# State-space mixer, residual with layer norms, and top-4 mixture of experts

A Trainium2 kernel in raw Bass, and a series of changes to it. Each change is traced through the code, then its result is given.

The first phase walks eight batches of four 128-token chunks in the interleaved sequence `ORDER`, with the next batch's projections (`s`) and step sizes (`p`) placed among the current batch's chunk work (`a`, `b`, `v`, `r`, `n`, `t`). The tensor engine projects, transposes and accumulates in PSUM banks such as `p_seg`, `p_misc`, `p_y` and `p_state`; the scalar engine copies, scales and exponentiates, while the vector and GpSimd engines do the elementwise work and the normalisations. Buffers such as `am`, `xs`, `decay` and `ce` have two copies chosen by `q % 2`, and `a_dt`, `dt` and `xbc` have two chosen by `par`. Within this phase the order between engines comes from named semaphores that completed instructions increment, and the waits in the walk compare them with values built from `b`, `q` and `j = b * QS + q`. Later phases route the tokens, run the routed and shared experts with split high and low weights, and normalise the result.

## The inputs

The reference program's inputs, by name, type and shape:

~~~text
L0_attn_u: float32 [8, 512, 256]
L0_attn_W_in: float32 [256, 1156]
L0_attn_conv_w: float32 [640, 4]
L0_attn_conv_b: float32 [640]
L0_attn_dt_bias: float32 [4]
L0_attn_A_log: float32 [4]
L0_attn_D: float32 [4]
L0_attn_norm_w: float32 [512]
L0_attn_W_out: float32 [512, 256]
L0_ffn_router_w: float32 [16, 256]
L0_ffn_w_gate: float32 [16, 256, 176]
L0_ffn_w_up: float32 [16, 256, 176]
L0_ffn_w_down: float32 [16, 176, 256]
L0_ffn_sh_gate: float32 [256, 704]
L0_ffn_sh_up: float32 [256, 704]
L0_ffn_sh_down: float32 [704, 256]
L0_ffn_sh_gate_w: float32 [256, 1]
~~~

## The kernel

This version passes the check below. Parts that the changes do not touch are left out, as marked.

~~~python
import numpy as np
import concourse.bass as bass
from concourse import mybir
from contextlib import ExitStack
BATCH, SEQ, D_MODEL = 8, 512, 256
TOKENS = BATCH * SEQ
HEADS, HEAD_DIM, STATE = 4, 128, 64
D_INNER = HEADS * HEAD_DIM
TAPS = 4
EXPERTS, TOP_K, I_MOE, I_SHARED = 16, 4, 176, 704
LN_EPS = 1e-5
P = 128
KD = D_MODEL // P
CHUNK = 128
QS = SEQ // CHUNK
TILES = TOKENS // P
GATES = EXPERTS + 1
PARTS = 3
XBC_TILES = (D_INNER + 2 * STATE) // P
W_IN_COLS = 2 * D_INNER + 2 * STATE + HEADS
DT_COL = W_IN_COLS - HEADS
ROUTED_CHUNKS = EXPERTS * I_MOE // P
SHARED_CHUNKS = -(-I_SHARED // P)
CHUNKS = ROUTED_CHUNKS + SHARED_CHUNKS
GROUP = 2
GROUPS = CHUNKS // GROUP
W_COLS = KD * P * 2 + D_MODEL
G_OFF, U_OFF, D_OFF = 0, KD * P, 2 * KD * P
def sandwich_kernel(nc, u, w_in, w_out, small_d,
                    gates_w, moe_w, ident_d, causal_d, later_d, index_d, spread_d, out):
    F32, F32R, BF16, U32 = mybir.dt.float32, mybir.dt.float32r, mybir.dt.bfloat16, mybir.dt.uint32
    ALU, ACT, AX = mybir.AluOpType, mybir.ActivationFunctionType, mybir.AxisListType
    whole = ExitStack()
    sems = {}
    def sem(name):
        if name not in sems:
            sems[name] = whole.enter_context(nc.semaphore(name))
        return sems[name]
    def hold(engine):
        engine.sem_inc(sem("held"), 1)
    def f32(ap):
        return ap.bitcast(F32)
    with whole:
        x1_dram = nc.dram_tensor("x1_scratch", (TILES, P, D_MODEL), F32, kind="Internal").ap()
        def alloc(stack, name, shape, dt=F32):
            return stack.enter_context(nc.sbuf_tensor(name, shape, dt))
# ... lines 47 to 52 left out
        with ExitStack() as st:
# ... lines 54 to 122 left out
            def bank(name, dt=F32):
                return st.enter_context(nc.psum_tensor(name, [P, 512], dt))
# ... lines 125 to 127 left out
            CB, BT = slice(0, P), slice(P, P + STATE)
            DTT = slice(192, 192 + QS * HEADS)
            ORDER = ["s0", "a0", "a1", "b0", "p", "a2", "b1", "v0", "a3", "r0", "b2", "n0", "v1",
                     "la", "r1", "t0", "b3", "lb", "n1", "v2", "r2", "t1", "lc", "n2", "v3", "t2",
                     "r3", "s1", "n3", "t3"]
            def late(b, first):
                return isinstance(b, int) and b >= first
            def base(b):
                return b * 10 + 7 - late(b, BATCH - 1)
            def use_s(b, n):
                if isinstance(b, int) and b == 0:
                    return n // 2 + 3
                if n < NT // 2:
                    return b * 10 - 2 + n // 2
                return b * 10 - 3 - late(b, BATCH - 1) + (6 + (n - 3) // 2 if n % 2 else 8 + (n - 4) // 2)
            def use_v(b, q):
                return base(b) + q + 1 + 3 * (not late(b, BATCH - 1)) + (q == 3 and not late(b, BATCH - 2))
            def use_t(b, q):
                return (base(b) + q + 1 + 2 * (not late(b, BATCH - 1)) + (q >= 2 and not late(b, BATCH - 2))
                        + 3 * (q == 3 and not late(b, BATCH - 1)))
            def use_l(b, k):
                return b + 1 if isinstance(b, int) and b < 2 else b * 10 - 6 - 2 * k
            def before(b, q):
                return b * QS + max(q - 1, 0)
# ... lines 152 to 174 left out
            CONV_ORDER = [HEADS, *range(HEADS)]
            TILE_ORDER = [("dt", 0), ("x", HEADS)]
            for m in range(HEADS):
                TILE_ORDER += [("x", m), ("z", m)]
            NT = len(TILE_ORDER)
            def tiles(half):
                return list(enumerate(TILE_ORDER))[half * NT // 2:(half + 1) * NT // 2]
            with nc.Block() as block:
# ... lines 183 to 185 left out
                    def x_load(b):
                        sp.wait_ge(sem("x_normed"), b)
                        sp.dma_start(x_in[:], u_tiles(b)).then_inc(sem("x_loaded"), 16)
                    u4 = u.rearrange("b (q p) d -> b p q d", p=P)
                    def u_tiles(b):
                        return u4[b] if isinstance(b, int) else u4[bass.ds(b, 1)].rearrange("a p q d -> (a p) q d")
# ... lines 192 to 199 left out
                    def tile_of(ap, j):
                        return ap[j] if isinstance(j, int) else ap[bass.ds(j, 1)].rearrange("a p d -> (a p) d")
                    def v(b, par, q):
                        j = b * QS + q
                        sp.wait_ge(sem(f"x1_done{q % 2}"), b * 2 + q // 2)
                        sp.dma_start(x_res[q % 2][:], tile_of(x_tiles, j)).then_inc(sem(f"res_loaded{q % 2}"), 16)
                    def r(b, par, q):
                        j = b * QS + q
                        sp.wait_ge(sem(f"x1_done{q % 2}"), b * 2 + q // 2 + 1)
                        sp.dma_start(tile_of(x1_dram, j), x1[q % 2][:]).then_inc(sem(f"x1_stored{q % 2}"), 16)
                    def la(b):
                        if isinstance(b, int) and b == 0:
                            return
                        x_load(b)
# ... lines 214 to 217 left out
                def _(pool):
# ... lines 219 to 221 left out
                    def la(b):
                        pool.wait_ge(sem("ve0_done"), b + 1)
                        nc.gpsimd.tensor_tensor(rs0[:], ve0[:], exponent[:], ALU.pow).then_inc(sem("rs0_done"), 1)
                    def a(b, par, q):
                        j, c = b * QS + q, q % 2
                        if q < QS - 1:
                            pool.wait_ge(sem("xs_done"), j + 1)
                            pool.wait_ge(sem("decay_done"), j + 1)
                            pool.wait_ge(sem("state_filled"), b * 3 + q)
                            nc.gpsimd.tensor_tensor(xw[:], xs[c][:], decay[c][:, :, P - 1:P].to_broadcast([P, HEADS, P]), ALU.mult).then_inc(sem("xw_done"), 1)
                        if q:
                            pool.wait_ge(sem("ce_done"), j + 1)
                            nc.gpsimd.tensor_tensor(ce[c][:], ce[c][:], c_act[par][:, q * P:(q + 1) * P].unsqueeze(1).to_broadcast([P, 2, P]), ALU.mult).then_inc(sem("ce_c_done"), 1)
                        pool.wait_ge(sem("silu_done"), (b + 1) * XBC_TILES)
                        pool.wait_ge(sem("y_sum_done"), before(b, q))
                        nc.gpsimd.tensor_tensor(xd[c][:], xbc[par][:, 0:HEADS, q * P:(q + 1) * P], d_row.unsqueeze(2).to_broadcast([P, HEADS, P]), ALU.mult).then_inc(sem("xd_done"), 1)
                    def bb(b, par, q):
                        j, c = b * QS + q, q % 2
                        if 0 < q < QS - 1:
                            pool.wait_ge(sem("state_done"), b * 3 + q)
                            pool.wait_ge(sem("carry_done"), b + 1)
                            nc.gpsimd.tensor_tensor(state_dec[:], state[:], carry[par][:, q * 2:(q + 1) * 2].unsqueeze(2).to_broadcast([P, 2, P]), ALU.mult).then_inc(sem("state_dec_done"), 1)
                        pool.wait_ge(sem("yg_hi_done"), j + 1)
                        pool.wait_ge(sem("yg_done"), j + 1)
                        pool.wait_ge(sem("v_filled"), before(b, q))
                        nc.gpsimd.tensor_tensor(yg_lo[c][:], yg[:], f32(yg_hi[c][:]), ALU.subtract).then_inc(sem("yg_lo_done"), 1)
                        pool.wait_ge(sem("ysq_done"), j + 1)
                        nc.gpsimd.tensor_tensor(sq_pair[:], ysq[:, 0:2, :], ysq[:, 2:4, :], ALU.add).then_inc(sem("sq_pair_done"), 1)
                        pool.wait_ge(sem("sq_pair_done"), j + 1)
                        nc.gpsimd.tensor_tensor(sq_sum[c][:], sq_pair[:, 0, :], sq_pair[:, 1, :], ALU.add).then_inc(sem("sq_sum_done"), 1)
                    def v(b, par, q):
                        pool.wait_ge(sem("ve1_done"), b * QS + q + 1)
                        nc.gpsimd.tensor_tensor(rs1[:], ve1[:], exponent[:, 0:1], ALU.pow).then_inc(sem("rs1_done"), 1)
                    def r(b, par, q):
                        pool.wait_ge(sem("ve2_done"), b * QS + q + 1)
                        nc.gpsimd.tensor_tensor(rs2[:], ve2[:], exponent[:, 0:1], ALU.pow).then_inc(sem("rs2_done"), 1)
                    walk({**nothing, "la": la, "a": a, "b": bb, "v": v, "r": r}, pool.Fori)
                @block.scalar
                def _(act):
                    act.wait_ge(sem("consts_loaded"), 16 * 5)
                    act.wait_ge(sem("win_loaded"), 16)
                    nc.scalar.activation(win_hi[:], win_raw, ACT.Copy).then_inc(sem("win_hi_done"), 1)
                    nc.scalar.activation(rw_hi[:], rw_raw[:], ACT.Copy).then_inc(sem("rw_hi_done"), 1)
                    nc.scalar.activation(aneg_row[:], alog_row, ACT.Exp).then_inc(sem("a_exp"), 1)
                    act.wait_ge(sem("wo_loaded"), 16)
# ... lines 267 to 269 left out
                    act.wait_ge(sem("wo_scaled_done"), 1)
                    nc.scalar.activation(wo_hi[:], wo_scaled, ACT.Copy).then_inc(sem("wo_hi_done"), 1)
                    def lc(b):
                        for k in range(KD):
                            act.wait_ge(sem("xt_filled"), b * 2 + k + 1)
                            nc.scalar.activation(xt_hi[:, k, bass.ds(b * SEQ, SEQ)], pa[k][:], ACT.Copy).then_inc(sem("xt_hi_done"), 1)
                    def silu(b, par, o):
                        m = CONV_ORDER[o]
# ... lines 278 to 281 left out
                        else:
                            nc.scalar.activation(xbc[par][0:STATE, m, :], src[0:STATE, :], ACT.Silu)
                            nc.scalar.activation(c_act[par][0:STATE, :], src[STATE:P, :], ACT.Silu)
                            nc.scalar.activation(c_act[par][STATE:P, :], src[STATE:P, :], ACT.Silu).then_inc(sem("silu_done"), 1)
                    def s(b, par, half):
                        if half == 0:
                            if not isinstance(b, int) or b > 1:
                                act.wait_ge(sem("y_filled"), (b - 1) * QS)
                                act.wait_ge(sem("yg_done"), (b - 1) * QS)
                            else:
                                act.wait_ge(sem("wo_lo_done"), 1)
                                act.wait_ge(sem("win_lo_done"), 1)
                        for n, (kind, m) in tiles(half):
                            act.wait_ge(sem("proj_filled"), b * NT + n + 1)
                            src = pa[n % 2]
                            free = sem(f"pa{n % 2}_free")
                            if kind == "dt":
                                if not (isinstance(b, int) and b == 0):
                                    act.wait_ge(sem("dtt_filled"), b)
                                nc.scalar.activation(dt_rows[:], src[0:HEADS, :], ACT.Copy).then_inc(free, 1)
                            elif kind == "z":
                                nc.scalar.activation(gate_z[par][:, m, :], src[:], ACT.Silu).then_inc(free, 1)
                            else:
                                o = CONV_ORDER.index(m)
                                act.wait_ge(sem("conv_done"), b * XBC_TILES + max(o - 1, 0))
                                if isinstance(b, int) and b == 0 and o == 0:
                                    act.wait_ge(sem("pads_zero"), 1)
                                nc.scalar.activation(conv_in[o % 2][:, TAPS - 1:], src[:], ACT.Copy).then_inc(sem("conv_in_done"), 1)
                                act.wait_ge(sem("silu_done"), b * XBC_TILES + max(o - 1, 0))
                                nc.scalar.activation(conv_acc[o % 2][:], src[:], ACT.Identity, bias=conv_bias[:, m:m + 1], scale=conv_taps[:, m, TAPS - 1:TAPS]).then_inc(free, 1)
                                if o:
                                    silu(b, par, o - 1)
                        if half:
                            silu(b, par, XBC_TILES - 1)
                    def p(b, par):
                        if isinstance(b, int) and b == 0:
                            nc.scalar.preload_act_table_set("natural_log_exp_and_others")
                        act.wait_ge(sem("dt_nabs_done"), b + 1)
                        nc.scalar.activation(dt_e[:], dt_nabs[:], ACT.Exp).then_inc(sem("dt_e_done"), 1)
                        act.wait_ge(sem("dt_e_done"), b + 1)
                        nc.scalar.activation(dt_l[:], dt_e[:], ACT.Ln, bias=1.0).then_inc(sem("dt_l_done"), 1)
                    def a(b, par, q):
                        j, c = b * QS + q, q % 2
                        if q == 0:
                            nc.scalar.preload_act_table_set("natural_log_exp_and_others")
                        act.wait_ge(sem("a_dt_done"), b + 1)
                        act.wait_ge(sem("seg_filled"), before(b, q))
                        for h in range(HEADS):
                            nc.scalar.activation(am[c][:, h, :], later[:], ACT.Copy, scale=a_dt[par][:, q * HEADS + h:q * HEADS + h + 1])
                        nc.scalar.activation(am_all[c][:], a_dt[par][:, q * HEADS:(q + 1) * HEADS].rearrange("p (h g) -> p g h", h=2).unsqueeze(3).to_broadcast([P, 2, 2, STATE]), ACT.Copy).then_inc(sem("am_done"), 1)
                        if q == 0:
                            act.wait_ge(sem("tot_filled"), b + 1)
                            act.wait_ge(sem("state_dec_done"), b * 2)
                            nc.scalar.activation(carry[par][:], p_state[:, 0:QS * 2], ACT.Exp).then_inc(sem("carry_done"), 1)
                        act.wait_ge(sem("cb_done"), j + 1)
                        act.wait_ge(sem("state_filled"), b * 3 + (0, 0, 1, 2)[q])
                        nc.scalar.activation(b_tok[c][:], p_misc[:, BT], ACT.Copy).then_inc(sem("b_tok_done"), 1)
                        act.wait_ge(sem("xt_tok_filled"), j + 1)
                        act.wait_ge(sem("y_filled"), before(b, q))
                        act.wait_ge(sem("xw_done"), b * 3 + (0, 0, 1, 2)[q])
                        for h in range(HEADS):
                            last = nc.scalar.activation(xs[c][:, h, :], p_xt[:, h * P:(h + 1) * P], ACT.Copy, scale=dt[par][:, q * HEADS + h:q * HEADS + h + 1])
                        last.then_inc(sem("xs_done"), 1)
                        act.wait_ge(sem("seg_filled"), j + 1)
                        act.wait_ge(sem("mix_done"), before(b, q))
                        nc.scalar.activation(decay[c][:].rearrange("p h l -> p (h l)"), p_seg[:], ACT.Exp).then_inc(sem("decay_done"), 1)
                        act.wait_ge(sem("ce_c_done"), b * 3 + (0, 0, 0, 1)[q])
                        act.wait_ge(sem("y_filled"), before(b, q))
                        nc.scalar.activation(ce[c][:].rearrange("p h l -> p (h l)"), p_cum[:, 0:2 * P], ACT.Exp).then_inc(sem("ce_done"), 1)
                    def bb(b, par, q):
                        j, c = b * QS + q, q % 2
                        act.wait_ge(sem("yg_done"), j + 1)
                        act.wait_ge(sem("v_filled"), before(b, q))
                        act.wait_ge(sem("yg_lo_done"), before(b, q))
                        nc.scalar.activation(yg_hi[c][:], yg[:], ACT.Copy).then_inc(sem("yg_hi_done"), 1)
                        act.wait_ge(sem("sq_pair_done"), j)
                        nc.scalar.activation(ysq[:], yg[:], ACT.Square).then_inc(sem("ysq_done"), 1)
                    def t(b, par, q):
                        j = b * QS + q
                        act.wait_ge(sem("t2_filled"), j + 1)
                        nc.scalar.activation(xt_hi[:, :, bass.ds(j * P, P)], pa[1][:, 0:KD * P].rearrange("p (k n) -> p k n", k=KD), ACT.Copy).then_inc(sem("t2_hi_done"), 1)
                    walk({**nothing, "lc": lc, "s": s, "p": p, "a": a, "b": bb, "t": t}, act.Fori)
                @block.vector
                def _(dve):
# ... lines 366 to 368 left out
                    def setup():
                        dve.wait_ge(sem("win_hi_done"), 1)
                        nc.vector.tensor_tensor(win_lo[:], win_raw, f32(win_hi[:]), ALU.subtract).then_inc(sem("win_lo_done"), 1)
                        dve.wait_ge(sem("rw_hi_done"), 1)
                        nc.vector.tensor_tensor(rw_lo[:], rw_raw[:], f32(rw_hi[:]), ALU.subtract).then_inc(sem("rw_lo_done"), 1)
                        dve.wait_ge(sem("a_exp"), 1)
                        nc.vector.tensor_scalar(aneg_row[:], aneg_row[:], -1.0, None, ALU.mult).then_inc(sem("a_neg"), 1)
                        dve.wait_ge(sem("wo_hi_done"), 1)
                        nc.vector.tensor_tensor(wo_lo[:], wo_scaled, f32(wo_hi[:]), ALU.subtract).then_inc(sem("wo_lo_done"), 1)
                    def la(b):
# ... lines 379 to 387 left out
                        dve.wait_ge(sem("mv0_done"), b + 1)
                        nc.vector.tensor_scalar(ve0[:].unsqueeze(2), mv0[:, :, 1:2], LN_EPS, None, ALU.add).then_inc(sem("ve0_done"), 1)
                    def lb(b):
                        dve.wait_ge(sem("rs0_done"), b + 1)
                        dve.wait_ge(sem("xt_filled"), b * 2)
                        for q in range(QS):
                            last = nc.vector.tensor_scalar(x_norm[:, q, :], x_in[:, q, :], mv0[:, q, 0:1], rs0[:, q:q + 1], ALU.subtract, ALU.mult)
                        last.then_inc(sem("x_normed"), 1)
                    def lc(b):
                        for k in range(KD):
                            dve.wait_ge(sem("xt_hi_done"), b * 2 + k + 1)
                            part = bass.ds(b * SEQ, SEQ)
                            nc.vector.tensor_tensor(xt_lo[:, k, part], pa[k][:], f32(xt_hi[:, k, part]), ALU.subtract).then_inc(sem(f"pa{k}_free"), 1)
                        if isinstance(b, int) and b == 1:
                            setup()
                    def s(b, par, half):
                        for slot, (kind, m) in tiles(half):
                            if kind != "x":
                                continue
                            o = CONV_ORDER.index(m)
                            dve.wait_ge(sem("conv_in_done"), b * XBC_TILES + o + 1)
                            dve.wait_ge(sem(f"pa{slot % 2}_free"), use_s(b, slot))
                            for k in range(TAPS - 1):
                                last = nc.vector.scalar_tensor_tensor(conv_acc[o % 2][:], conv_in[o % 2][:, k:k + SEQ], conv_taps[:, m, k:k + 1], conv_acc[o % 2][:], ALU.mult, ALU.add)
                                if k < TAPS - 2:
                                    last.then_inc(sem("tap_done"), 1)
                                    dve.wait_ge(sem("tap_done"), (b * XBC_TILES + o) * (TAPS - 2) + k + 1)
                            last.then_inc(sem("conv_done"), 1)
                        if half:
                            return
                        dve.wait_ge(sem("dtt_filled"), b + 1)
                        nc.vector.tensor_tensor(dt_y[:].rearrange("p (q h) -> p q h", h=HEADS), p_misc[:, DTT].rearrange("p (q h) -> p q h", h=HEADS), dtb_row.unsqueeze(1).to_broadcast([P, QS, HEADS]), ALU.add).then_inc(sem("dt_y_done"), 1)
                        dve.wait_ge(sem("dt_y_done"), b + 1)
                        nc.vector.tensor_scalar(dt_neg[:], dt_y[:], -1.0, None, ALU.mult).then_inc(sem("dt_neg_done"), 1)
                        dve.wait_ge(sem("dt_neg_done"), b + 1)
                        nc.vector.tensor_tensor(dt_nabs[:], dt_y[:], dt_neg[:], ALU.min).then_inc(sem("dt_nabs_done"), 1)
                    def p(b, par):
                        dve.wait_ge(sem("dt_l_done"), b + 1)
                        nc.vector.scalar_tensor_tensor(dt[par][:], dt_y[:], 0.0, dt_l[:], ALU.max, ALU.add).then_inc(sem("dt_done"), 1)
                        dve.wait_ge(sem("dt_done"), b + 1)
                        nc.vector.tensor_tensor(a_dt[par][:].rearrange("p (q h) -> p q h", h=HEADS), dt[par][:].rearrange("p (q h) -> p q h", h=HEADS), aneg_row[:].unsqueeze(1).to_broadcast([P, QS, HEADS]), ALU.mult).then_inc(sem("a_dt_done"), 1)
                    def a(b, par, q):
                        j, c = b * QS + q, q % 2
                        dve.wait_ge(sem("misc_filled"), j + 1)
                        nc.vector.tensor_tensor(cb[c][:], p_misc[:, CB], causal[:], ALU.mult).then_inc(sem("cb_done"), 1)
                        dve.wait_ge(sem("cb_done"), j + 1)
                        dve.wait_ge(sem("decay_done"), j + 1)
                        dve.wait_ge(sem("y_filled"), before(b, q))
                        nc.vector.tensor_tensor(mix[c][:], decay[c][:], cb[c][:].unsqueeze(1).to_broadcast([P, HEADS, P]), ALU.mult).then_inc(sem("mix_done"), 1)
                    def bb(b, par, q):
                        j, c = b * QS + q, q % 2
                        dve.wait_ge(sem("y_filled"), j + 1)
                        if q < QS - 1:
                            dve.wait_ge(sem("state_filled"), b * 3 + q + 1)
                            if q:
                                dve.wait_ge(sem("state_dec_done"), b * 2 + q)
                                nc.vector.tensor_tensor(state[:], state_dec[:], p_state[:, 0:2 * P].rearrange("p (h l) -> p h l", h=2), ALU.add).then_inc(sem("state_done"), 1)
                            else:
                                nc.vector.tensor_copy(state[:], p_state[:, 0:2 * P].rearrange("p (h l) -> p h l", h=2)).then_inc(sem("state_done"), 1)
                        dve.wait_ge(sem("yg_done"), j)
                        dve.wait_ge(sem("xd_done"), j + 1)
                        nc.vector.tensor_tensor(y_sum[:], xd[c][:], p_y[:].rearrange("p (h l) -> p h l", h=HEADS), ALU.add).then_inc(sem("y_sum_done"), 1)
                        dve.wait_ge(sem("y_sum_done"), j + 1)
                        dve.wait_ge(sem("yg_lo_done"), j)
                        dve.wait_ge(sem("ysq_done"), j)
                        nc.vector.tensor_tensor(yg[:], y_sum[:], gate_z[par][:, :, q * P:(q + 1) * P], ALU.mult).then_inc(sem("yg_done"), 1)
                    def v(b, par, q):
                        j = b * QS + q
                        dve.wait_ge(sem("v_filled"), j + 1)
                        nc.vector.bn_stats(st1[:], pa[0][:, 0:D_MODEL]).then_inc(sem("st1_done"), 1)
                        nc.vector.tensor_scalar(sse[:], pa[0][:, D_MODEL:D_MODEL + 1], 1.0 / D_INNER, LN_EPS, ALU.mult, ALU.add).then_inc(sem("sse_done"), 1)
                        dve.wait_ge(sem("st1_done"), j + 1)
                        hold(dve)
                        nc.vector.bn_aggr(mv1[:], st1[:]).then_inc(sem("mv1_done"), 1)
                        dve.wait_ge(sem("mv1_done"), j + 1)
                        dve.wait_ge(sem("sse_done"), j + 1)
                        nc.vector.scalar_tensor_tensor(ve1[:], sse[:], LN_EPS, mv1[:, 1:2], ALU.mult, ALU.add).then_inc(sem("ve1_done"), 1)
                    def r(b, par, q):
                        j, c = b * QS + q, q % 2
                        dve.wait_ge(sem("rs1_done"), j + 1)
                        nc.vector.tensor_scalar(shifted[:], pa[0][:, 0:D_MODEL], mv1[:, 0:1], rs1[:], ALU.subtract, ALU.mult).then_inc(sem("pa0_free"), 1)
                        dve.wait_ge(sem("pa0_free"), use_v(b, q))
                        dve.wait_ge(sem(f"res_loaded{c}"), (b * 2 + q // 2) * 16 + 16)
                        dve.wait_ge(sem(f"x1_stored{c}"), (b * 2 + q // 2) * 16)
                        nc.vector.tensor_tensor(x1[c][:], x_res[c][:], shifted[:], ALU.add).then_inc(sem(f"x1_done{c}"), 1)
                        dve.wait_ge(sem(f"x1_done{c}"), b * 2 + q // 2 + 1)
                        nc.vector.bn_stats(st2[:], x1[c][:]).then_inc(sem("st2_done"), 1)
# ... lines 475 to 477 left out
                        dve.wait_ge(sem("mv2_done"), j + 1)
                        nc.vector.tensor_scalar(ve2[:], mv2[:, 1:2], LN_EPS, None, ALU.add).then_inc(sem("ve2_done"), 1)
                    def n(b, par, q):
                        j, c = b * QS + q, q % 2
                        dve.wait_ge(sem("rs2_done"), j + 1)
                        dve.wait_ge(sem("t2_filled"), j)
                        nc.vector.tensor_scalar(xn2[:], x1[c][:], mv2[:, 0:1], rs2[:], ALU.subtract, ALU.mult).then_inc(sem("xn2_done"), 1)
                    def t(b, par, q):
                        j = b * QS + q
                        dve.wait_ge(sem("t2_hi_done"), j + 1)
                        part = bass.ds(j * P, P)
                        nc.vector.tensor_tensor(xt_lo[:, :, part], pa[1][:, 0:KD * P].rearrange("p (k n) -> p k n", k=KD), f32(xt_hi[:, :, part]), ALU.subtract).then_inc(sem("pa1_free"), 1)
                    walk({**nothing, "la": la, "lb": lb, "lc": lc, "s": s, "p": p, "a": a, "b": bb, "v": v, "r": r, "n": n, "t": t}, dve.Fori)
                @block.tensor
                def _(pe):
                    pe.wait_ge(sem("consts_loaded"), 16 * 5)
                    pe.wait_ge(sem("pool_consts"), 1)
                    def three(out, lh, ll, rh, rl, start, stop):
                        nc.tensor.matmul(out, lh, rh, start=start, stop=False)
                        nc.tensor.matmul(out, lh, rl, start=False, stop=False)
                        return nc.tensor.matmul(out, ll, rh, start=False, stop=stop)
                    def lc(b):
                        pe.wait_ge(sem("x_normed"), b + 1)
                        for k in range(KD):
                            pe.wait_ge(sem(f"pa{k}_free"), use_l(b, k) - 1)
                            for q in range(QS):
                                last = nc.tensor.transpose(pa[k][:, q * P:(q + 1) * P], x_norm[:, q, k * P:(k + 1) * P], ident[:])
                            last.then_inc(sem("xt_filled"), 1)
                    def s(b, par, half):
                        if isinstance(b, int) and b == 0:
                            pe.wait_ge(sem("win_lo_done"), 1)
                        for n, (kind, m) in tiles(half):
                            pe.wait_ge(sem(f"pa{n % 2}_free"), use_s(b, n) - 1)
                            if kind == "dt":
                                c0, w = DT_COL, HEADS
                            elif kind == "z":
                                c0, w = m * P, P
                            else:
                                c0, w = D_INNER + m * P, P
                            for k in range(KD):
                                part = bass.ds(b * SEQ, SEQ)
                                last = three(pa[n % 2][0:w, :], win_hi[:, k, c0:c0 + w], win_lo[:, k, c0:c0 + w],
                                             xt_hi[:, k, part], xt_lo[:, k, part], k == 0, k == KD - 1)
                            last.then_inc(sem("proj_filled"), 1)
                        if half:
                            return
                        if not (isinstance(b, int) and b == 0):
                            pe.wait_ge(sem("cb_done"), (b - 1) * QS)
                            pe.wait_ge(sem("b_tok_done"), (b - 1) * QS)
                        hold(pe)
                        for q in range(QS):
                            last = nc.tensor.transpose(p_misc[:, 192 + q * HEADS:192 + (q + 1) * HEADS], dt_rows[:, q * P:(q + 1) * P], ident[0:HEADS, 0:HEADS])
                        last.then_inc(sem("dtt_filled"), 1)
                    def a(b, par, q):
                        j, c = b * QS + q, q % 2
                        ts = slice(q * P, (q + 1) * P)
                        if q == 0:
                            if not (isinstance(b, int) and b == BATCH - 1):
                                pe.wait_ge(sem("dt_y_done"), b + 2)
                            pe.wait_ge(sem("silu_done"), (b + 1) * XBC_TILES)
                            pe.wait_ge(sem("a_dt_done"), b + 1)
                        pe.wait_ge(sem("cb_done"), j)
                        pe.wait_ge(sem("b_tok_done"), j)
                        if q == 0:
                            pe.wait_ge(sem("state_done"), b * 3)
                            totals = a_dt[par][:].rearrange("p (q h g) -> p h q g", h=2, g=2)
                            for half in range(2):
                                last = nc.tensor.matmul(p_state[half * STATE:(half + 1) * STATE, 0:QS * 2], ones[:, 0:STATE], totals[:, half], start=True, stop=True)
                            last.then_inc(sem("tot_filled"), 1)
                        nc.tensor.matmul(p_misc[:, CB], xbc[par][0:STATE, HEADS, ts], c_act[par][0:STATE, ts], start=True, stop=True)
                        nc.tensor.transpose(p_misc[:, BT], xbc[par][0:STATE, HEADS, ts], ident[0:STATE, 0:STATE]).then_inc(sem("misc_filled"), 1)
                        pe.wait_ge(sem("xs_done"), j)
                        for h in range(HEADS):
                            last = nc.tensor.transpose(p_xt[:, h * P:(h + 1) * P], xbc[par][:, h, ts], ident[:])
                        last.then_inc(sem("xt_tok_filled"), 1)
                        pe.wait_ge(sem("am_done"), j + 1)
                        pe.wait_ge(sem("decay_done"), j)
                        pe.wait_ge(sem("ce_done"), j)
                        for h in range(HEADS):
                            nc.tensor.matmul(p_seg[:, h * P:(h + 1) * P], am[c][:, h, :], causal[:], start=True, stop=True)
                        for g in range(2):
                            last = nc.tensor.matmul(p_cum[:, g * P:(g + 1) * P], am_all[c][:, g].rearrange("p h n -> p (h n)"), causal[:], start=True, stop=True)
                        last.then_inc(sem("seg_filled"), 1)
                    def bb(b, par, q):
                        j, c = b * QS + q, q % 2
                        pe.wait_ge(sem("xs_done"), j + 1)
                        pe.wait_ge(sem("mix_done"), j + 1)
                        pe.wait_ge(sem("y_sum_done"), j)
                        if q:
                            pe.wait_ge(sem("ce_c_done"), b * 3 + q)
                            pe.wait_ge(sem("state_done"), b * 3 + q)
                        def inside(h):
                            return nc.tensor.matmul(p_y[:, h * P:(h + 1) * P], xs[c][:, h, :], mix[c][:, h, :], start=(h == 0), stop=(q == 0), skip_group_check=True)
                        def carried(h):
                            rows = slice(h // 2 * STATE, (h // 2 + 1) * STATE)
                            return nc.tensor.matmul(p_y[:, h * P:(h + 1) * P], state[rows, h % 2, :], ce[c][rows, h % 2, :], start=False, stop=True, skip_group_check=True)
                        inside(0)
                        inside(1)
                        if q:
                            carried(0)
                            carried(1).then_inc(sem("lower_rows_done"), 1)
                        inside(2)
                        last = inside(3)
                        if q:
                            pe.wait_ge(sem("lower_rows_done"), b * 3 + q)
                            carried(2)
                            last = carried(3)
                        last.then_inc(sem("y_filled"), 1)
                        if q < QS - 1:
                            pe.wait_ge(sem("xw_done"), b * 3 + q + 1)
                            pe.wait_ge(sem("b_tok_done"), j + 1)
                            pe.wait_ge(sem("state_done"), b * 3 + q)
                            if q == 0:
                                pe.wait_ge(sem("carry_done"), b + 1)
                            for half in range(2):
                                last = nc.tensor.matmul(p_state[half * STATE:(half + 1) * STATE, 0:2 * P], b_tok[c][:], xw[:, 2 * half:2 * half + 2, :].rearrange("p h l -> p (h l)"), start=True, stop=True)
                            last.then_inc(sem("state_filled"), 1)
                    def v(b, par, q):
                        j, c = b * QS + q, q % 2
                        if isinstance(b, int) and b == 0 and q == 0:
                            pe.wait_ge(sem("wo_lo_done"), 1)
                        pe.wait_ge(sem("pa0_free"), use_v(b, q) - 1)
                        pe.wait_ge(sem("sq_sum_done"), j + 1)
                        pe.wait_ge(sem("yg_lo_done"), j + 1)
# ... lines 602 to 613 left out
        with ExitStack() as st:
# ... lines 615 to 618 left out
            with ExitStack() as rt:
# ... lines 620 to 641 left out
                p_logit = [rt.enter_context(nc.psum_tensor(f"p_logit{i}", [P, 512], F32)) for i in range(2)]
                p_tok = [rt.enter_context(nc.psum_tensor(f"p_tok{i}", [P, 512], F32)) for i in range(2)]
                p_comb = [rt.enter_context(nc.psum_tensor(f"p_comb{i}", [P, 1024], BF16)) for i in range(2)]
                CT = 8
                with nc.Block() as block:
                    @block.sync
                    def _(sp):
                        for dst, src in ((index[:], index_d), (spread[:], spread_d.bitcast(BF16))):
                            sp.dma_start(dst, src).then_inc(sem("router_consts"), 16)
                    @block.scalar
                    def _(act):
                        with act.Fori(0, BATCH // 2) as p:
                            for i in range(2):
                                act.wait_ge(sem(f"logit_filled{i}"), p + 1)
                                act.wait_ge(sem(f"logit_turned{i}"), p)
                                nc.scalar.activation(logit_rows[i][:], p_logit[i][0:GATES, :], ACT.Copy).then_inc(sem(f"logit_rows_done{i}"), 1)
                        act.wait_ge(sem("shifted2_done"), 1)
                        nc.scalar.activation(expd[:], shifted2[:], ACT.Exp)
                        nc.scalar.activation(sg_e[:].unsqueeze(2), logits[:, :, EXPERTS:], ACT.Exp, scale=-1.0).then_inc(sem("exps_done"), 1)
                        for r in range(TILES // CT):
                            act.wait_ge(sem("comb_turned"), r + 1)
                            nc.scalar.activation(comb_t[:, r * CT * P:(r + 1) * CT * P], p_comb[r % 2][0:PARTS * GATES, :], ACT.Copy).then_inc(sem("comb_t_done"), 1)
                    @block.vector
                    def _(dve):
                        steps = [0]
                        def then(ins):
                            steps[0] += 1
                            ins.then_inc(sem("router_step"), 1)
                            dve.wait_ge(sem("router_step"), steps[0])
                        def wide(ap, n):
                            return ap.unsqueeze(2).to_broadcast([P, TILES, n])
                        nc.vector.tensor_copy(ident_b[:], ident[:]).then_inc(sem("ident_b_done"), 1)
                        with dve.Fori(0, BATCH // 2) as p:
                            for i in range(2):
# ... lines 676 to 712 left out
                    def _(pool):
                        nc.gpsimd.memset(acc[:], 0.0).then_inc(sem("acc_zero"), 1)
# ... lines 715 to 742 left out
            with ExitStack() as mo:
# ... lines 744 to 752 left out
                def mbank(name, n=512):
                    return mo.enter_context(nc.psum_tensor(name, [P, n], F32))
# ... lines 755 to 783 left out
                    def _(sp):
                        with sp.Fori(0, GROUPS) as g:
                            for c in range(GROUP):
                                sp.wait_ge(sem(f"w_ready{c}"), g)
                                sp.dma_start(raw[c][:], moe_w[bass.ds(g * GROUP + c, 1)].rearrange("a p n -> (a p) n")).then_inc(sem(f"raw_loaded{c}"), 16)
                    @block.scalar
                    def _(act):
                        def prep(g, half, uses):
                            act.wait_ge(sem(f"group_done{half}"), uses)
                            for c in range(GROUP):
                                act.wait_ge(sem(f"raw_loaded{c}"), g * 16 + 16)
                                nc.scalar.activation(w_hi[half][c][:], raw[c][:], ACT.Copy).then_inc(sem(f"w_hi_done{c}"), 1)
                        def up(g, half, t, c):
                            i = g * BATCH + t
                            act.wait_ge(sem(f"g_filled{c}"), i + 1)
                            act.wait_ge(sem(f"weighted_done{c}"), i)
                            nc.scalar.activation(silu_g[c][:], p_g[c][:], ACT.Silu).then_inc(sem(f"silu_g_done{c}"), 1)
# ... lines 801 to 812 left out
                        def prep(g, half, uses):
                            for c in range(GROUP):
                                pool.wait_ge(sem(f"w_hi_done{c}"), g + 1)
                                nc.gpsimd.tensor_tensor(w_lo[half][c][:], raw[c][:], f32(w_hi[half][c][:]), ALU.subtract).then_inc(sem(f"w_ready{c}"), 1)
# ... lines 817 to 867 left out
                            def out(q):
                                return p_out[q // 2][:, (q % 2) * D_MODEL:(q % 2 + 1) * D_MODEL]
# ... lines 870 to 893 left out
                    def _(sp):
                        with sp.Fori(0, BATCH // 2) as p:
                            for i in range(2):
                                sp.wait_ge(sem(f"final_done{i}"), p)
                                sp.dma_start(x1_in[i][:], x1_v[bass.ds(p * 2 + i, 1)].rearrange("a p q d -> (a p) q d")).then_inc(sem(f"x1_back{i}"), 16)
# ... lines 899 to 907 left out
                    def _(pool):
                        with pool.Fori(0, BATCH // 2) as p:
                            for i in range(2):
                                pool.wait_ge(sem(f"vef_done{i}"), p + 1)
                                nc.gpsimd.tensor_tensor(rsf[i][:], vef[i][:], exponent[:], ALU.pow).then_inc(sem(f"rsf_done{i}"), 1)
# ... lines 913 to 935 left out
_SHAPE_CONSTS = ("ident", "causal", "later", "index", "spread")
def _layout(inputs):
    def of(name):
        return np.asarray(inputs["L0_" + name])
# ... lines 940 to 954 left out
    spread = (np.tile(one, (PARTS, 1)).view(np.uint32) >> 16).astype(np.uint16).reshape(PARTS * GATES, CHUNKS, P)
    index = np.tile(np.arange(EXPERTS, dtype=np.float32), (P, 1))
    small = np.concatenate(
        [np.transpose(of("attn_conv_w").reshape(XBC_TILES, P, TAPS), (1, 0, 2)).reshape(P, -1),
         of("attn_conv_b").reshape(XBC_TILES, P).T, of("attn_norm_w").reshape(HEADS, P).T]
        + [np.tile(of("attn_" + n), (P, 1)) for n in ("dt_bias", "A_log", "D")], axis=1)
    return {**{"attn_" + n: of("attn_" + n) for n in ("u", "W_in", "W_out")}, "small": small, "gates": gates, "moe": moe,
            "ident": np.eye(P, dtype=np.float32), "causal": causal, "later": later, "index": index, "spread": spread}
def kernel(**inputs):
# ... lines 964 to 967 left out
    for name, a in _layout(inputs).items():
        a = np.ascontiguousarray(a)
        arrays[f"in_{name}"] = a
        args.append(nc.dram_tensor(f"in_{name}", a.shape, mybir.dt.from_np(a.dtype), kind="ExternalInput").ap())
    args.append(nc.dram_tensor("out_0", (BATCH, SEQ, D_MODEL), mybir.dt.float32, kind="ExternalOutput").ap())
# ... lines 973 to 976 left out
~~~

## The check

Each version is built for the chip and then run in the instruction-level simulator with its race detector on. The run must end, and the outputs must be finite and agree with the reference within bounds. A version can fail by a data race (a PSUM bank conflict among them), a semaphore race, a deadlock, NaN or inf, wrong values, a read of memory that it has not written, or a refusal by the build. The simulator fills memory that was never written with NaN and refuses most reads of bytes that still belong to an earlier tile.

## Change 1, to the kernel above

~~~diff
--- before.py
+++ after.py
@@ -320,6 +320,14 @@
                         nc.scalar.activation(dt_e[:], dt_nabs[:], ACT.Exp).then_inc(sem("dt_e_done"), 1)
                         act.wait_ge(sem("dt_e_done"), b + 1)
                         nc.scalar.activation(dt_l[:], dt_e[:], ACT.Ln, bias=1.0).then_inc(sem("dt_l_done"), 1)
+                        if isinstance(b, int) and b == 0:
+                            steps_ahead(0, 0, 0)
+                    def steps_ahead(b, par, q):
+                        c = q % 2
+                        act.wait_ge(sem("a_dt_done"), b + 1)
+                        for h in range(HEADS):
+                            nc.scalar.activation(am[c][:, h, :], later[:], ACT.Copy, scale=a_dt[par][:, q * HEADS + h:q * HEADS + h + 1])
+                        nc.scalar.activation(am_all[c][:], a_dt[par][:, q * HEADS:(q + 1) * HEADS].rearrange("p (h g) -> p g h", h=2).unsqueeze(3).to_broadcast([P, 2, 2, STATE]), ACT.Copy).then_inc(sem("am_done"), 1)
                     def a(b, par, q):
                         j, c = b * QS + q, q % 2
                         if q == 0:
@@ -503,6 +511,15 @@
                             for q in range(QS):
                                 last = nc.tensor.transpose(pa[k][:, q * P:(q + 1) * P], x_norm[:, q, k * P:(k + 1) * P], ident[:])
                             last.then_inc(sem("xt_filled"), 1)
+                    def turn_steps(b):
+                        pe.wait_ge(sem("pa0_free"), use_s(b, 0))
+                        if not (isinstance(b, int) and b == 0):
+                            pe.wait_ge(sem("cb_done"), (b - 1) * QS)
+                            pe.wait_ge(sem("b_tok_done"), (b - 1) * QS)
+                        hold(pe)
+                        for q in range(QS):
+                            last = nc.tensor.transpose(p_misc[:, 192 + q * HEADS:192 + (q + 1) * HEADS], dt_rows[:, q * P:(q + 1) * P], ident[0:HEADS, 0:HEADS])
+                        last.then_inc(sem("dtt_filled"), 1)
                     def s(b, par, half):
                         if isinstance(b, int) and b == 0:
                             pe.wait_ge(sem("win_lo_done"), 1)
~~~

The change makes the scalar `p` of batch 0 call a new `steps_ahead`, which fills `am[0]` and `am_all[0]` and increments `am_done`, and defines an uncalled `turn_steps`. Two things are to be checked: whether `am_done` at `j + 1` means in the tensor engine's `a` that chunk `j`'s `am` and `am_all` are written, and whether every scalar write of `am[0]` is ordered against the `p_seg` matmuls reading it.

`steps_ahead(0, 0, 0)` fills `am[0]` and `am_all[0]` and brings `am_done` to 1. Scalar `a`, left whole by the diff, fills both again for chunk 0 and brings it to 2, so the fill that `a` makes for chunk `j` is increment `j + 2`. The tensor engine asks `pe.wait_ge(sem("am_done"), j + 1)`. Chunk 0 is let through by the fill in `p`, with the fill in `a` still to come.

That second fill waits for `a_dt_done` at 1, already met, and for `seg_filled` at `before(0, 0)`, which is 0. Neither holds it behind a matmul. Past `am_done` at 1, the tensor engine's waits on `decay_done` and `ce_done` ask for 0, and its `p_seg` matmuls read `am[0]`. Nothing orders the second write and this read.

Both fills of chunk 0 write equal bytes, so this pair alone would leave the values right. Chunk 1, met later, is harmed: its wait for 2 is met by the refill of `am[0]`, while `am[1]` may be unwritten. `turn_steps` has no caller.

Verdict: it fails with a data race.

Result: the version failed with a data race.

~~~text
RaceCondition: Single-core race (core 0)
READ(am0) without proper synchronization with prior op WRITE(am0) which is Activation instruction #54, but this READ is only synchronized with Activation instructions through #52.
Prior Instruction I-761 : ACT Activation wait:S[seg_filled]>=R[Activation_tmp_708] out=[dt.float32@am0_set:[[512, 128], [1, 128]]] in=[dt.float32@later_set:[[128, 128], [1, 128]], 0, dt.float32@a_dt0_set:[[16, 128], [1, 1]], 0] func=ActivationFunctionType.Copy 
Current Instruction I-3083 :  PE Matmult wait:S[ce_done]>=R[PE_tmp_3048] out=[dt.float32@p_seg_set:[[512, 128], [1, 128]]] in=[dt.float32@causal_set:[[128, 128], [1, 128]], dt.float32@am0_set:[[512, 128], [1, 128]]] start_tensor_calc=True stop_tensor_calc=True tile_size=(128, 128) tile_position=(0, 0) 
~~~

## Change 2, to the kernel above

~~~diff
--- before.py
+++ after.py
@@ -320,15 +320,18 @@
                         nc.scalar.activation(dt_e[:], dt_nabs[:], ACT.Exp).then_inc(sem("dt_e_done"), 1)
                         act.wait_ge(sem("dt_e_done"), b + 1)
                         nc.scalar.activation(dt_l[:], dt_e[:], ACT.Ln, bias=1.0).then_inc(sem("dt_l_done"), 1)
-                    def a(b, par, q):
-                        j, c = b * QS + q, q % 2
-                        if q == 0:
-                            nc.scalar.preload_act_table_set("natural_log_exp_and_others")
+                        if isinstance(b, int) and b == 0:
+                            steps_ahead(0, 0, 0)
+                    def steps_ahead(b, par, q):
+                        c = q % 2
                         act.wait_ge(sem("a_dt_done"), b + 1)
-                        act.wait_ge(sem("seg_filled"), before(b, q))
                         for h in range(HEADS):
                             nc.scalar.activation(am[c][:, h, :], later[:], ACT.Copy, scale=a_dt[par][:, q * HEADS + h:q * HEADS + h + 1])
                         nc.scalar.activation(am_all[c][:], a_dt[par][:, q * HEADS:(q + 1) * HEADS].rearrange("p (h g) -> p g h", h=2).unsqueeze(3).to_broadcast([P, 2, 2, STATE]), ACT.Copy).then_inc(sem("am_done"), 1)
+                    def a(b, par, q):
+                        j, c = b * QS + q, q % 2
+                        if q == 0:
+                            nc.scalar.preload_act_table_set("natural_log_exp_and_others")
                         if q == 0:
                             act.wait_ge(sem("tot_filled"), b + 1)
                             act.wait_ge(sem("state_dec_done"), b * 2)
@@ -348,6 +351,10 @@
                         act.wait_ge(sem("ce_c_done"), b * 3 + (0, 0, 0, 1)[q])
                         act.wait_ge(sem("y_filled"), before(b, q))
                         nc.scalar.activation(ce[c][:].rearrange("p h l -> p (h l)"), p_cum[:, 0:2 * P], ACT.Exp).then_inc(sem("ce_done"), 1)
+                        if q < QS - 1:
+                            steps_ahead(b, par, q + 1)
+                        elif not late(b, BATCH - 1):
+                            steps_ahead(b + 1, 1 - par, 0)
                     def bb(b, par, q):
                         j, c = b * QS + q, q % 2
                         act.wait_ge(sem("yg_done"), j + 1)
@@ -400,6 +407,13 @@
                             nc.vector.tensor_tensor(xt_lo[:, k, part], pa[k][:], f32(xt_hi[:, k, part]), ALU.subtract).then_inc(sem(f"pa{k}_free"), 1)
                         if isinstance(b, int) and b == 1:
                             setup()
+                    def step_sizes(b):
+                        dve.wait_ge(sem("dtt_filled"), b + 1)
+                        nc.vector.tensor_tensor(dt_y[:].rearrange("p (q h) -> p q h", h=HEADS), p_misc[:, DTT].rearrange("p (q h) -> p q h", h=HEADS), dtb_row.unsqueeze(1).to_broadcast([P, QS, HEADS]), ALU.add).then_inc(sem("dt_y_done"), 1)
+                        dve.wait_ge(sem("dt_y_done"), b + 1)
+                        nc.vector.tensor_scalar(dt_neg[:], dt_y[:], -1.0, None, ALU.mult).then_inc(sem("dt_neg_done"), 1)
+                        dve.wait_ge(sem("dt_neg_done"), b + 1)
+                        nc.vector.tensor_tensor(dt_nabs[:], dt_y[:], dt_neg[:], ALU.min).then_inc(sem("dt_nabs_done"), 1)
                     def s(b, par, half):
                         for slot, (kind, m) in tiles(half):
                             if kind != "x":
@@ -503,6 +517,15 @@
                             for q in range(QS):
                                 last = nc.tensor.transpose(pa[k][:, q * P:(q + 1) * P], x_norm[:, q, k * P:(k + 1) * P], ident[:])
                             last.then_inc(sem("xt_filled"), 1)
+                    def turn_steps(b):
+                        pe.wait_ge(sem("pa0_free"), use_s(b, 0))
+                        if not (isinstance(b, int) and b == 0):
+                            pe.wait_ge(sem("cb_done"), (b - 1) * QS)
+                            pe.wait_ge(sem("b_tok_done"), (b - 1) * QS)
+                        hold(pe)
+                        for q in range(QS):
+                            last = nc.tensor.transpose(p_misc[:, 192 + q * HEADS:192 + (q + 1) * HEADS], dt_rows[:, q * P:(q + 1) * P], ident[0:HEADS, 0:HEADS])
+                        last.then_inc(sem("dtt_filled"), 1)
                     def s(b, par, half):
                         if isinstance(b, int) and b == 0:
                             pe.wait_ge(sem("win_lo_done"), 1)
@@ -519,15 +542,8 @@
                                 last = three(pa[n % 2][0:w, :], win_hi[:, k, c0:c0 + w], win_lo[:, k, c0:c0 + w],
                                              xt_hi[:, k, part], xt_lo[:, k, part], k == 0, k == KD - 1)
                             last.then_inc(sem("proj_filled"), 1)
-                        if half:
-                            return
-                        if not (isinstance(b, int) and b == 0):
-                            pe.wait_ge(sem("cb_done"), (b - 1) * QS)
-                            pe.wait_ge(sem("b_tok_done"), (b - 1) * QS)
-                        hold(pe)
-                        for q in range(QS):
-                            last = nc.tensor.transpose(p_misc[:, 192 + q * HEADS:192 + (q + 1) * HEADS], dt_rows[:, q * P:(q + 1) * P], ident[0:HEADS, 0:HEADS])
-                        last.then_inc(sem("dtt_filled"), 1)
+                            if n == 1:
+                                turn_steps(b)
                     def a(b, par, q):
                         j, c = b * QS + q, q % 2
                         ts = slice(q * P, (q + 1) * P)
~~~

The change moves the filling of `am` and `am_all` one chunk ahead into `steps_ahead`, without its `seg_filled` wait, and the `dt_rows` transposes into `turn_steps` after projection tile 1. Two things are to be checked: whether `am[c]` and `am_all[c]` are rewritten only after their last matmul has read them, and whether the `a_dt_done` wait for batch `b + 1` closing scalar `a` can always be met.

`steps_ahead(0, 0, 0)` makes `am_done` 1, and scalar `a` on chunk `j` ends by filling chunk `j + 1`. Chunk `j`'s fill is therefore increment `j + 1`, the tensor engine's wait; 1 + 31 fills serve 32 chunks. The fill for `j + 1` overwrites buffers last read by chunk `j - 1`. Earlier in the same `a` stands `act.wait_ge(sem("seg_filled"), j + 1)`, given by chunk `j`'s last `p_cum` matmul. The Trainium skill's TensorE page says matmuls complete in program order, so the older reads are over.

After `q == 3` the wait is `a_dt_done` at `b + 2`, from vector `p` of batch `b + 1`. Scalar `a` at `q == 0` waits for `tot_filled`, which needs `p` of batch `b`; the `"p"` after `"a0"` in `ORDER` is thus batch `b + 1`'s, ahead of `"a3"`. Vector work before it is `s0`, `a0`, `a1`, `b0`, whose scalar inputs also precede `"a3"`.

`turn_steps` waits for `pa0_free` at `use_s(b, 0)`, the `dt_rows` copy's increment, so its transposes read finished rows.

Verdict: it passes the check.

Result: the version passed the check.

## Change 3, on top of change 2

~~~diff
--- before.py
+++ after.py
@@ -427,14 +427,8 @@
                                     last.then_inc(sem("tap_done"), 1)
                                     dve.wait_ge(sem("tap_done"), (b * XBC_TILES + o) * (TAPS - 2) + k + 1)
                             last.then_inc(sem("conv_done"), 1)
-                        if half:
-                            return
-                        dve.wait_ge(sem("dtt_filled"), b + 1)
-                        nc.vector.tensor_tensor(dt_y[:].rearrange("p (q h) -> p q h", h=HEADS), p_misc[:, DTT].rearrange("p (q h) -> p q h", h=HEADS), dtb_row.unsqueeze(1).to_broadcast([P, QS, HEADS]), ALU.add).then_inc(sem("dt_y_done"), 1)
-                        dve.wait_ge(sem("dt_y_done"), b + 1)
-                        nc.vector.tensor_scalar(dt_neg[:], dt_y[:], -1.0, None, ALU.mult).then_inc(sem("dt_neg_done"), 1)
-                        dve.wait_ge(sem("dt_neg_done"), b + 1)
-                        nc.vector.tensor_tensor(dt_nabs[:], dt_y[:], dt_neg[:], ALU.min).then_inc(sem("dt_nabs_done"), 1)
+                            if o == 0:
+                                step_sizes(b)
                     def p(b, par):
                         dve.wait_ge(sem("dt_l_done"), b + 1)
                         nc.vector.scalar_tensor_tensor(dt[par][:], dt_y[:], 0.0, dt_l[:], ALU.max, ALU.add).then_inc(sem("dt_done"), 1)
~~~

The change moves the vector engine's computation of `dt_y`, `dt_neg` and `dt_nabs` from the end of the first half of `s` to just after its first convolution, through `step_sizes`. Two things are to be checked: whether the earlier `dtt_filled` wait can be met without work the vector engine has yet to issue, and whether the previous batch's `dt_y` and `dt_nabs` have been read before being overwritten.

`step_sizes(b)` runs once per batch, after `o == 0`, which is tile 1. Its `dtt_filled` at `b + 1` comes from `turn_steps(b)`, issued right after tile 1's projection. Tile 0 already asked `pa0_free` for `use_s(b, 0) - 1`, so the one increment missing is the scalar copy into `dt_rows`, which needs tile 0's `proj_filled` and `dtt_filled` at `b`. The other counts, `cb_done` and `b_tok_done` at `(b - 1) * QS`, and `y_filled` and `yg_done` at the same value, end with batch `b - 2`, whose chunks precede `"s0"` of batch `b`. Nothing later on the vector queue is needed.

`dt_y` of batch `b - 1` is last read by vector `p`, which then waits for `dt_done` at `b`. `dt_nabs` is read by the scalar Exp; `dt_e_done` gates the Ln, and vector `p` waits for its `dt_l_done` at `b`. That Exp also waited for `dt_nabs_done`, so `dt_neg` has been read. These waits precede `s(b, par, 0)` on the vector queue. From batch 1 on, `p_misc` is next written in the tensor engine's `a`, behind `dt_y_done` at `b + 1`. After batch 0 the next write is `turn_steps(1)`, behind the `dt_rows` copy of batch 1, which follows scalar `p` of batch 0 and its wait on `dt_nabs_done`.

Verdict: it passes the check.

Result: the version passed the check.
